# A change to a kernel

A Trainium2 kernel in raw Bass. Each change is traced through the code before it is run; then its result is given, and at the end why.

## The inputs

From the reference program:

~~~python
kernel_name = 'mk_metaformer_d1_conv_nchw256_r4_a75307'
~~~

The reference program's inputs, by name, type and shape:

~~~text
x: float32 [32, 64, 56, 56]
L0_conv_weight: float32 [64, 64, 3, 3]
L0_conv_gamma: float32 [64]
L0_conv_beta: float32 [64]
L0_ffn_Wr: float32 [64, 8]
L0_ffn_br: float32 [8]
L0_ffn_W1: float32 [8, 64, 64]
L0_ffn_b1: float32 [8, 64]
L0_ffn_g1: float32 [8, 64]
L0_ffn_be1: float32 [8, 64]
L0_ffn_m1: float32 [8, 64]
L0_ffn_v1: float32 [8, 64]
L0_ffn_W2: float32 [8, 64, 64]
L0_ffn_b2: float32 [8, 64]
L0_ffn_g2: float32 [8, 64]
L0_ffn_be2: float32 [8, 64]
L0_ffn_m2: float32 [8, 64]
L0_ffn_v2: float32 [8, 64]
L0_ffn_Wo: float32 [8, 64, 64]
L0_ffn_bo: float32 [8, 64]
~~~

## The kernel

This version passes the check below. Parts that the changes do not touch are left out, as marked.

~~~python
from contextlib import ExitStack
import concourse.bass as bass
from concourse import mybir
F32 = mybir.dt.float32
F32R = mybir.dt.float32r
F16 = mybir.dt.float16
BF16 = mybir.dt.bfloat16
I32 = mybir.dt.int32
ALU = mybir.AluOpType
ACT = mybir.ActivationFunctionType
AX = mybir.AxisListType
P = 128
B, C, H, W = 32, 64, 56, 56
E = 8
PAIRS = E // 2
RP = H // 2
KERNEL = 3
TAPS = KERNEL * KERNEL
GA = 4
KG = RP // GA
NA = KG * W
TWOS = B // 2
XRING = 2
SRING = 2
TILES = ((0, 0), (1, 1), (0, 1), (1, 0))
STEPS = 2
G = 4
BG = B // G
NG = BG * W
QUADS = E // 4
UNITS = G * QUADS
POINTS = 6
LN_EPS, BN1_EPS, BNF_EPS = 1e-5, 1e-5, 1e-3
EXP_MASK = 0x7F800000
SQRT2 = 2.0 ** 0.5
class Schedule:
    def __init__(self, t, x1, centre, power, var, root, square, inv, logits, gate, turn, wb):
        self.t, self.x1, self.centre, self.power = t, x1, centre, power
        self.var, self.root, self.square, self.inv = var, root, square, inv
        self.logits, self.gate, self.turn, self.wb = logits, gate, turn, wb
def metaformer_kernel(nc, x, cw, gamma, beta, Wr, br, W1, b1, g1, be1, m1, v1, W2, b2, g2, be2, m2, v2, Wo, bo, out):
    with ExitStack() as ctx:
        def sb(name, shape, dt, to=ctx):
            return to.enter_context(nc.sbuf_tensor(name, shape, dt))
        def sem(name):
            return ctx.enter_context(nc.semaphore(name))
# ... lines 47 to 50 left out
        centre64 = sb("centre64", [P, C], F32)
# ... lines 52 to 59 left out
        w1 = sb("w1", [P, E * C], F32)
# ... lines 61 to 71 left out
        OLD_MEAN, OLD, NEW, MEANS, MEAN, MINUS_MEAN = bn[:, 17:18], bn[:, 18:20], bn[:, 20:22], bn[:, 22:23], bn[:, 12:13], bn[:, 30:31]
# ... lines 73 to 85 left out
        xa = sb("xa", [P, XRING, 2, GA, NA], F32, early)
# ... lines 87 to 95 left out
        xc = sb("xc", [P, 2, STEPS, 2, NG], F32)
# ... lines 97 to 108 left out
        wb = sb("wb", [P, 2, PAIRS, 2, W], F32)
        gconst = sb("gconst", [P, 2, W], F32)
        rs_rows = nc.dram_tensor("rs_rows", [2, 2, STEPS, 2, NG], F32).ap()
        gate_rows = nc.dram_tensor("gate_rows", [2, E, 2, W], F32).ap()
        ps = ctx.enter_context(nc.psum_tensor("ps", [P, 8, 512], F32))
        L1_BANKS, L2_BANKS, ACC_BANKS, FIRST_BANKS = 0, (2, 4), 6, (4, 0)
# ... lines 115 to 121 left out
        f_act = sem("f_act")
        s_act = sem("s_act")
        s_pe = sem("s_pe")
        s_xa = [sem(f"s_xa{i}") for i in range(XRING)]
        a_centred = sem("a_centred")
        a_signed = sem("a_signed")
        a_conv = sem("a_conv")
        a_kept = sem("a_kept")
# ... lines 130 to 137 left out
        centre_done = sem("centre_done")
        xc_kept = sem("xc_kept")
# ... lines 140 to 150 left out
        c2_full = sem("c2_full")
        c2_done = sem("c2_done")
# ... lines 153 to 187 left out
        A_BANKS, CONV_BANKS = (0, 2), (4, 6)
        N_CW, N_W2, N_FFN = 4, 3, 29
        def xa_slot(m):
            return m % XRING
        N_XA = 64
        LATE = 2
        NEW_SHARE = LATE / TWOS
        FOLD_VAR = 3
        FOLD_ALL = 34
        HALVES = POINTS * UNITS
        STEADY = Schedule(
            t=(9, 15, 21, 27), x1=(16, 21, 36, 39), centre=(31, 43), power=(33, 45),
            var=52, root=54, square=56, inv=(58, 60), logits=85, gate=86, turn=89, wb=94)
        AHEAD = Schedule(
            t=(0, 0, 0, 0), x1=(0, 0, 0, 0), centre=(), power=(),
            var=3, root=3, square=3, inv=(3, 3), logits=5, gate=6, turn=7, wb=8)
        def places_at(when, h):
            return [g for g in range(len(when)) if when[g] == h]
        def body_of_chunks(chunk):
            for k in range(RP):
                chunk(k, k % 2, k == 0, min(RP - 1 - k, 2))
        def prep_point(prep, k, s, left, half):
            if left:
                prep(STEADY, k + 1, 1 - s, half + HALVES)
            if left > 1:
                prep(STEADY, k + 2, s, half)
        with nc.Block() as block:
            @block.sync
            def _(sp):
                for s in stored:
                    sp.sem_inc(s, 16)
                for h in range(2):
                    sp.dma_start(cwt[64 * h:64 * h + 64], cw).then_inc(s_cw, 16)
                    sp.dma_start(gb[64 * h:64 * h + 64, 0:1], gamma.rearrange("(c o) -> c o", o=1)).then_inc(s_cw, 16)
                def load_images(m):
                    if m >= XRING:
                        sp.wait_ge(a_centred, GA * (m - XRING) + GA)
                    for n in range(2):
                        for h in range(2):
                            xb = x[2 * m + (n ^ h), :, RP * h:RP * h + RP, :].rearrange("c k w -> c (k w)")
                            sp.dma_start(xa[64 * h:64 * h + 64, xa_slot(m), n].rearrange("p g e -> p (g e)"), xb).then_inc(s_xa[xa_slot(m)], 16)
                for m in range(TWOS):
                    load_images(m)
                def load_half(q, s, p):
                    images = slice(2 * BG * p, 2 * BG * p + 2 * BG)
                    for h in range(2):
                        sp.dma_start(xin[64 * h:64 * h + 64, s, images], x[images, :, RP * h + q, :].rearrange("b c w -> c b w")).then_inc(x_loaded[p], 16)
                sp.wait_ge(a_stats, 1)
                for q in range(2):
                    for p in range(STEPS):
                        if q:
                            sp.wait_ge(x_loaded[p], 32)
                        load_half(q, q, p)
                def spread_rs(q, s):
                    sp.wait_ge(rs_done, q + 1)
                    for h in range(2):
                        sp.dma_start(rs_rows[s, h].rearrange("p i n -> (p i) n"), rs[h:h + 97:32, :]).then_inc(rs_kept, 16)
                    sp.wait_ge(rs_kept, 32 * q)
                    for p in range(STEPS):
                        for h in range(2):
                            sp.dma_start(spread[64 * h:64 * h + 64, p],
                                         rs_rows[s, h, p:p + 1].broadcast_to([C, 2, NG])).then_inc(rb_loaded[p], 16)
                def spread_gates(q, s):
                    sp.wait_ge(wT_done, q + 1)
                    for a in range(2):
                        sp.dma_start(gate_rows[s, :, a], wT[E * a:E * a + E, :]).then_inc(gates_kept, 16)
                    sp.wait_ge(gates_kept, 32 * q)
                    for hi in range(2):
                        sp.dma_start(wb[64 * hi:64 * hi + 64, s].rearrange("p n a w -> p (n a w)"),
                                     gate_rows[s, PAIRS * hi:PAIRS * hi + PAIRS].rearrange("(o n) a w -> o (n a w)", o=1).broadcast_to([C, NG])).then_inc(wb_loaded, 16)
                def store(k, g):
                    images = slice(BG * g, BG * g + BG)
                    sp.wait_ge(sum_done, G * k + g + 1)
                    for h in range(2):
                        sp.dma_start(out[images, :, RP * h + k, :].rearrange("b c w -> c b w"),
                                     o[64 * h:64 * h + 64, images]).then_inc(stored[g], 16)
                def chunk(k, s, first, left):
                    if left > 1:
                        sp.wait_ge(x1g_done, G * k + 2)
                        load_half(k + 2, s, 0)
                    if not first:
                        store(k - 1, G - 1)
                    if left:
                        spread_rs(k + 1, 1 - s)
                    if left > 1:
                        sp.wait_ge(x1g_done, G * k + G)
                        load_half(k + 2, s, 1)
                    for g in range(G - 2):
                        store(k, g)
                    if left:
                        spread_gates(k + 1, 1 - s)
                    store(k, G - 2)
                    if not left:
                        store(k, G - 1)
                body_of_chunks(chunk)
                for s in stored:
                    sp.wait_ge(s, 32 * RP + 16)
            @block.gpsimd
            def _(pool):
# ... lines 287 to 291 left out
                nc.gpsimd.memset(var_ones[:], 0.0)
                pool.wait_ge(s_const, 2)
                nc.gpsimd.affine_select(out=ident[:], in_=ident[:], compare_op=ALU.not_equal, fill=1.0, base=0,
                                        pattern=[[-1, P]], channel_multiplier=1).then_inc(s_const, 1)
                for n, base in enumerate((0, C, -C)):
                    pool.wait_ge(s_const, 3 + n)
                    nc.gpsimd.affine_select(out=halves[:], in_=halves[:], compare_op=ALU.not_equal, fill=0.5, base=base,
                                            pattern=[[-1, P]], channel_multiplier=1).then_inc(s_const, 1)
                for h in range(2):
                    pool.wait_ge(s_const, 6 + h)
                    nc.gpsimd.memset(ones64[64 * h:64 * h + 64, 64 * h:64 * h + 64], 1.0 / C).then_inc(s_const, 1)
                for h in range(2):
                    pool.wait_ge(s_const, 8 + h)
                    nc.gpsimd.memset(var_ones[64 * h:64 * h + 64, h:h + 3:2], 1.0 / C).then_inc(s_const, 1)
                dma = pool.dma_start
                pool.wait_ge(a_centred, GA * 3)
                for i, vec in enumerate((g1, v1, g2, v2)):
                    dma(rows[:, i, :], vec.rearrange("(o e) h -> o (e h)", o=1).broadcast_to([P, E * C])).then_inc(s_ffn, 16)
                for i, vec in enumerate((g1, v1, b1, m1, be1)):
                    dma(cols[:, i, 0, :], vec.rearrange("(q two) h -> (two h) q", two=2), allow_slow_non_contiguous=True).then_inc(s_ffn, 16)
                for i, vec in enumerate((g2, v2, b2, m2, be2)):
                    for hi in range(2):
                        dma(cols[64 * hi:64 * hi + 64, i, 1, :], vec.rearrange("(t n) h -> t h n", t=2)[hi], allow_slow_non_contiguous=True).then_inc(s_ffn, 16)
                for hi in range(2):
                    dma(wraw[64 * hi:64 * hi + 64], W1.rearrange("e d h -> d e h")).then_inc(s_ffn, 16)
                    dma(wo[64 * hi:64 * hi + 64], Wo.rearrange("(t n) h c -> t h n c", t=2)[hi]).then_inc(s_ffn, 16)
                dma(gb[0:64, 1:2], beta.rearrange("(c o) -> c o", o=1)).then_inc(s_ffn, 16)
                dma(gb[64:128, 1:2], beta.rearrange("(c o) -> c o", o=1)).then_inc(s_ffn, 16)
                for hi in range(2):
                    dma(brb[:, hi, :], br.rearrange("(o e) -> o e", o=1).broadcast_to([W, E])).then_inc(s_ffn, 16)
                dma(w2raw[:], W2.rearrange("(q two) h k -> (two h) q k", two=2)).then_inc(s_w2, 16)
                pool.wait_ge(s_zero, 2)
                for hi in range(2):
                    dma(wr[64 * hi:64 * hi + 64, :], Wr).then_inc(s_ffn, 16)
                    dma(expert_const[E * hi:E * hi + E, 64 * hi:64 * hi + 64], bo).then_inc(s_w2, 16)
                T = nc.gpsimd
                count = [0]
                def step(ins):
                    count[0] += 1
                    ins.then_inc(f_pool, 1)
                    pool.wait_ge(f_pool, count[0])
                def inverse_root(var, first):
                    step(T.tensor_tensor(var, var, first, ALU.mult))
                    step(T.tensor_tensor(var, var, first, ALU.mult))
                    step(T.tensor_scalar(var, var, -0.5, 1.5, ALU.mult, ALU.add))
                    step(T.tensor_tensor(first, first, var, ALU.mult))
                def row(i):
                    return rows[:, i, :]
                def col(i):
                    return cols[:, i].rearrange("p a q -> p (a q)")
                pool.wait_ge(s_const, 10)
                pool.wait_ge(s_ffn, 16 * N_FFN)
                step(T.tensor_scalar(row(1), row(1), BNF_EPS, None, ALU.add))
                step(T.tensor_scalar(row(3), row(3), BNF_EPS, None, ALU.add))
# ... lines 346 to 370 left out
                def norm(q, s, p):
                    pool.wait_ge(rb_loaded[p], 32 * q)
                    nc.gpsimd.tensor_tensor(xc[:, s, p], xc[:, s, p], spread[:, p], ALU.mult).then_inc(u_done[p], 1)
                FEAT_STEPS = 3
                def feature(q, s):
                    for p in range(STEPS):
                        pool.wait_ge(u_done[p], q + 2)
                    pool.wait_ge(logits_done, q + 1)
                    nc.gpsimd.tensor_tensor(feat2[:], xc[:, s, 0], xc[:, s, 1], ALU.add).then_inc(p_feat, 1)
                    for n, half in enumerate((NG // 2, NG // 4)):
                        pool.wait_ge(p_feat, FEAT_STEPS * q - FEAT_STEPS + n + 1)
                        nc.gpsimd.tensor_tensor(feat2[:, :, 0:half], feat2[:, :, 0:half], feat2[:, :, half:2 * half], ALU.add).then_inc(p_feat, 1)
                    pool.wait_ge(p_feat, FEAT_STEPS * q)
                    nc.gpsimd.tensor_tensor(feat[:], feat2[:, :, 0:W], feat2[:, :, W:2 * W], ALU.add).then_inc(feat_done, 1)
                def add_const(k, s, g):
                    if g == 0:
                        pool.wait_ge(g_done, k + 1)
                    pool.wait_ge(stored[g], 32 * k + 16)
                    images = slice(BG * g, BG * g + BG)
                    nc.gpsimd.tensor_tensor(o[:, images, :], xin[:, s, images, :], gconst[:, s:s + 1, :].broadcast_to([P, BG, W]),
                                            ALU.add).then_inc(x1g_done, 1)
                def add_upper(k, g):
                    pool.wait_ge(upper_done, G * k + g + 2)
                    pool.wait_ge(out_done, G * k + g + 2)
                    og = o[:, BG * g:BG * g + BG, :].rearrange("p b w -> p (b w)")
                    nc.gpsimd.tensor_tensor(og, og, upper[:], ALU.add).then_inc(sum_done, 1)
                def chunk(k, s, first, left):
                    for g in range(G - 1):
                        add_const(k, s, g)
                    if not first:
                        add_upper(k - 1, G - 1)
                    add_const(k, s, G - 1)
                    add_upper(k, 0)
                    if left:
                        for p in range(STEPS):
                            norm(k + 1, 1 - s, p)
                        feature(k + 1, 1 - s)
                    add_upper(k, 1)
                    add_upper(k, 2)
                    if not left:
                        add_upper(k, G - 1)
                body_of_chunks(chunk)
            @block.tensor
            def _(pe):
# ... lines 415 to 421 left out
                                  start=True, stop=True)
                last.then_inc(s_pe, 1)
                def centre_images(m, turn, slot, g):
                    if g == 0:
                        pe.wait_ge(s_xa[slot], N_XA * turn + N_XA)
                    pe.wait_ge(a_signed, GA * m + g + 1)
                    pe.sem_inc(a_free, 1)
                    for low, high in TILES:
                        rows_ = slice(64 * low, 64 * low + 64)
                        last = mm(ps[64 * high:64 * high + 64, A_BANKS[g % 2] + low, 0:NA], centre64[rows_, :],
                                  xa[rows_, slot, low ^ high, g, :], start=True, stop=True)
                    last.then_inc(a_centred, 1)
                def conv_images(m, slot, g):
                    if g == 0:
                        pe.wait_ge(a_signed, GA * m + GA + 2)
                    pe.wait_ge(a_kept, GA * m + g + 1)
                    pe.sem_inc(a_free, 1)
                    for tap in range(TAPS):
                        ky, kx = tap // KERNEL, tap % KERNEL
                        for low, high in TILES:
                            rows_ = slice(64 * low, 64 * low + 64)
                            top = RP * high + KG * g + ky
                            last = mm(ps[64 * high:64 * high + 64, CONV_BANKS[g % 2] + low, 0:NA], convw[rows_, tap, :],
                                      sgn[rows_, slot, top:top + KG, kx:kx + W], start=(tap == 0), stop=(tap == TAPS - 1))
                    last.then_inc(a_conv, 1)
# ... lines 447 to 450 left out
                with pe.Fori(0, TWOS // 2 - 1) as r:
                    for i in range(2):
                        for g in range(GA):
                            centre_images(2 * r + (i + 1), r + i, 1 - i, g)
                            conv_images(2 * r + i, i, g)
                for m in (TWOS - 2, TWOS - 1):
                    for g in range(GA):
                        if m + 1 < TWOS:
                            centre_images(m + 1, (m + 1) // 2, 1, g)
                        conv_images(m, m % 2, g)
                pe.wait_ge(f_pool, FOLD_ALL)
                for a in range(2):
                    for n in range(PAIRS):
                        last = mm(ps[0:2 * E, L2_BANKS[0], C * a:C * a + C], c2sel[:, n, a, :], wo[:, n, :], start=(n == 0), stop=(n == PAIRS - 1))
                last.then_inc(c2_full, 1)
                pe.wait_ge(a_stats, TWOS + 1)
                mm(ps[:, 0, 0:1], halves[:], MEANS, start=True, stop=True).then_inc(s_pe, 1)
                pe.wait_ge(a_stats, TWOS + 2)
                mm(ps[:, 0, 1:2], halves_old[:], SQUARES[:, 0:1], start=True, stop=False)
                mm(ps[:, 0, 1:2], halves_new[:], SQUARES[:, 1:2], start=False, stop=True).then_inc(s_pe, 1)
                def layer1(k, s, u, i):
                    unit, g, q = UNITS * k + u, u // QUADS, u % QUADS + QUADS * i
                    pe.wait_ge(u_done[g // 2], k + 2)
                    if i:
                        pe.wait_ge(h_done[0], unit + 1)
                    elif not (isinstance(k, int) and k == 0 and u == 0):
                        pe.wait_ge(h_done[1], unit)
                    pe.sem_inc(l1_free, 1)
                    for two in range(2):
                        for ab in range(2):
                            half = slice(64 * ab, 64 * ab + 64)
                            last = mm(ps[64 * two:64 * two + 64, L1_BANKS + ab, 0:NG], w1[half, P * q + C * two:P * q + C * two + C],
                                      xc[half, s, g // 2, ab ^ (g % 2), :], start=True, stop=True)
                    last.then_inc(z1_full[i], 1)
                def layer2(k, u, ab, first, left):
                    unit, Q = UNITS * k + u, u % QUADS
                    if ab == 0:
                        for i in range(2):
                            pe.wait_ge(h_done[i], unit + 1)
                    pe.wait_ge(v_done[ab], unit + 1)
                    if ab == 0 and u == 0 and k:
                        pe.wait_ge(g_done, k + 1)
                    if ab == 0 and u == 1 and left:
                        pe.wait_ge(var_read, k + 2)
                    if ab == 1 and u == UNITS - 2 and left:
                        pe.wait_ge(logits_read, k + 2)
                    if ab == 0 and u == UNITS - 1 and left:
                        pe.wait_ge(wT_done, k + 2)
                    if ab == 1 and left > 1 and u in (5, 7):
                        pe.wait_ge(xc_kept, STEPS * k + 2 * STEPS + (1 if u == 5 else 2))
                    pe.sem_inc(l2_free, 1)
                    for low, i in ((0, 0), (1, 1), (0, 1), (1, 0)):
                        rows_ = slice(64 * low, 64 * low + 64)
                        last = mm(ps[64 * i:64 * i + 64, L2_BANKS[ab] + low, 0:NG], w2[rows_, Q + QUADS * i, :],
                                  h[rows_, u % 2, i, ab, :], start=True, stop=True)
                    last.then_inc(z2_full[ab], 1)
                def layer3(k, u, d):
                    unit, g, Q = UNITS * k + u, u // QUADS, u % QUADS
                    if d == 0:
                        for ab in range(2):
                            pe.wait_ge(v_done[ab], unit + 2)
                        if k == 0 and u == 0:
                            pe.wait_ge(g_done, 1)
# ... lines 514 to 523 left out
                def prep(at, q, s, h):
                    Y, Z = L2_BANKS
# ... lines 526 to 586 left out
                def chunk(k, s, first, left):
                    for u in range(UNITS):
                        following = (k, s, u + 1) if u + 1 < UNITS else (k + 1, 1 - s, 0)
                        before = (k, u - 1) if u else (k - 1, UNITS - 1)
                        some_follows = left or u + 1 < UNITS
                        some_before = u or not first
                        if some_follows:
                            layer1(*following, 0)
                        prep_point(prep, k, s, left, POINTS * u)
                        if u or not first:
                            layer2(k, u, 0, first, left)
                        prep_point(prep, k, s, left, POINTS * u + 1)
                        if some_before:
                            layer3(*before, 0)
                        prep_point(prep, k, s, left, POINTS * u + 2)
                        if some_follows:
                            layer1(*following, 1)
                        prep_point(prep, k, s, left, POINTS * u + 3)
                        layer2(k, u, 1, first, left)
                        prep_point(prep, k, s, left, POINTS * u + 4)
                        if some_before:
                            layer3(*before, 1)
                        prep_point(prep, k, s, left, POINTS * u + 5)
                    if not left:
                        for d in range(2):
                            layer3(k, UNITS - 1, d)
                def first_centre(p):
                    pe.wait_ge(x1_done, 2 * p + 2 + G)
                    for low, high in TILES:
                        rows_ = slice(64 * low, 64 * low + 64)
                        g = 2 * p + (low ^ high)
                        last = mm(ps[64 * high:64 * high + 64, FIRST_BANKS[p] + low, 0:NG], centre64[rows_, :],
                                  xin[rows_, 0, BG * g:BG * g + BG, :], start=True, stop=True)
                    last.then_inc(centre_done, 1)
                def first_deviations():
                    pe.wait_ge(rs_done, 1)
                    pe.wait_ge(xc_kept, 1)
                    for xy in range(2):
                        for p, high in TILES:
                            rows_ = slice(64 * p, 64 * p + 64)
                            last = mm(ps[64 * high:64 * high + 64, L2_BANKS[xy] + p, 0:NG], pick[rows_, xy, high, :], rs[rows_, :],
                                      start=True, stop=True)
                    last.then_inc(first_spread, 1)
                for p in range(STEPS):
                    first_centre(p)
                prep(AHEAD, 0, 0, AHEAD.var)
                first_deviations()
                for i in range(2):
                    layer1(0, 0, 0, i)
                prep(AHEAD, 0, 0, AHEAD.logits)
                layer2(0, 0, 0, True, RP - 1)
                prep(STEADY, 1, 1, STEADY.centre[0])
# ... lines 639 to 643 left out
            def _(act):
                for s, n in ((a_signed, 2), (a_kept, 2), (upper_done, 1)):
                    act.sem_inc(s, n)
                A = nc.scalar.activation
# ... lines 648 to 654 left out
                def sign_images(m, g):
                    if g == 0 and m >= SRING:
                        act.wait_ge(a_conv, GA * (m - SRING) + GA)
                    act.wait_ge(a_centred, GA * m + g + 1)
                    rows_ = sgn[:, m % SRING, 1:H + 1, 1:W + 1].rearrange("p (two k) w -> p two k w", two=2)
                    A(rows_[:, :, KG * g:KG * g + KG, :], ps[:, A_BANKS[g % 2]:A_BANKS[g % 2] + 2, 0:NA].rearrange("p a (k w) -> p a k w", w=W),
                      ACT.Sign).then_inc(a_signed, 1)
                def keep_images(m, g):
                    act.wait_ge(a_conv, GA * m + g + 1)
                    A(y[:, KG * g:KG * g + KG, 2 * m:2 * m + 2, :].rearrange("p k b w -> p b k w"),
                      ps[:, CONV_BANKS[g % 2]:CONV_BANKS[g % 2] + 2, 0:NA].rearrange("p b (k w) -> p b k w", w=W), ACT.Copy).then_inc(a_kept, 1)
                def fold_roots():
                    act.wait_ge(f_pool, FOLD_VAR)
                    count = 0
                    for var, first in ((rows[:, 1, :], tmp[:, 0, :]), (cols[:, 1], cols[:, 5]), (rows[:, 3, :], tmp[:, 1, :])):
                        A(first, var, ACT.Ln).then_inc(f_act, 1)
                        act.wait_ge(f_act, count + 1)
                        A(first, first, ACT.Exp, scale=-0.5).then_inc(f_act, 1)
                        count += 2
                act.wait_ge(s_zero, 2)
                for g in range(GA):
                    sign_images(0, g)
                for m in range(TWOS):
                    for g in range(GA):
                        if m + 1 < TWOS:
                            sign_images(m + 1, g)
                        keep_images(m, g)
                    if m == TWOS // 2:
                        fold_roots()
                act.preload_act_table_set("sqrt_and_others")
                act.wait_ge(a_stats, TWOS + 3)
                A(bn[:, 11:12], bn[:, 10:11], ACT.Sqrt).then_inc(s_act, 1)
                act.preload_act_table_set("natural_log_exp_and_others")
                def layer1_out(k, u, i):
                    unit, q = UNITS * k + u, u % QUADS + QUADS * i
                    act.wait_ge(z1_full[i], unit + 1)
                    if not (isinstance(k, int) and k == 0 and u == 0):
                        act.wait_ge(z2_full[1], unit)
                    A(h[:, u % 2, i], ps[:, L1_BANKS:L1_BANKS + 2, 0:NG], ACT.Relu, bias=bias[:, 0, q:q + 1]).then_inc(h_done[i], 1)
                def take_upper(k, g):
                    act.wait_ge(l3_done, UNITS * k + QUADS * g + QUADS + RING2)
                    if not (isinstance(k, int) and k == 0 and g == 0):
                        act.wait_ge(sum_done, G * k + g)
                    A(upper[:], ps[:, ACC_BANKS + 1, 0:NG], ACT.Copy).then_inc(upper_done, 1)
                def prep(at, q, s, h):
                    Y, Z = L2_BANKS
                    if h == at.gate:
                        act.wait_ge(gate_sub, q + 1)
                        A(gate_e[:], gate[:], ACT.Exp).then_inc(gate_exp, 1)
                    for p in places_at(at.centre, h):
                        act.wait_ge(centre_done, STEPS * q + p + 1)
                        A(xc[:, s, p], ps[:, Z:Z + 2, 0:NG], ACT.Copy).then_inc(xc_kept, 1)
                    for p in places_at(at.power, h):
                        act.wait_ge(xc_kept, STEPS * q + p + 1)
                        act.wait_ge(u_done[p], q + 1)
                        A(spread[:, p], xc[:, s, p], ACT.Square).then_inc(xc_done, 1)
                    for g in places_at(at.t, h):
                        act.wait_ge(x1_done, G * q + g + 1)
                        yq = y[:, q, BG * g:BG * g + BG, :] if isinstance(q, int) else \
                            y[:, bass.ds(q, 1), BG * g:BG * g + BG, :].rearrange("p o b w -> p (o b) w")
                        A(t[:, g].rearrange("p (b w) -> p b w", w=W), yq, ACT.Relu, bias=OFFSET1, scale=SCALE).then_inc(t_done, 1)
                    if h == at.var:
                        act.wait_ge(var_done, q + 1)
                        A(rs[:], ps[:, Y, 0:NG], ACT.Ln, bias=LN_EPS).then_inc(root_steps, 1)
                        A(vareps[:], ps[:, Y, 0:NG], ACT.Copy, bias=LN_EPS).then_inc(var_read, 1)
                    if h == at.root:
                        act.wait_ge(root_steps, 2 * q + 1)
                        A(rs[:], rs[:], ACT.Exp, scale=-0.5).then_inc(root_steps, 1)
                    if h == at.square:
                        act.wait_ge(root_steps, 2 * q + 2)
                        A(sq[:], rs[:], ACT.Square).then_inc(root_done, 1)
                    if h == at.turn:
                        act.wait_ge(wT_full, q + 1)
                        if at is AHEAD:
                            act.wait_ge(placed_done, q + 1)
                        A(wT[0:2 * E, :], ps[0:2 * E, Y if at is STEADY else ACC_BANKS, 0:W], ACT.Copy).then_inc(wT_done, 1)
                    if h == at.wb:
                        if at is AHEAD:
                            act.wait_ge(wb_full, 1)
                            A(wb[:, s].rearrange("p a b w -> p (a b w)"), ps[:, ACC_BANKS + 1, 0:NG], ACT.Copy).then_inc(wb_done, 1)
                        act.wait_ge(g_full, q + 1)
                        A(gconst[:, s, :], ps[:, Y if at is STEADY else ACC_BANKS, 0:W], ACT.Copy, bias=-1.0).then_inc(g_done, 1)
                def chunk(k, s, first, left):
                    for u in range(UNITS):
                        following = (k, u + 1) if u + 1 < UNITS else (k + 1, 0)
                        if u == 1 and not first:
                            take_upper(k - 1, G - 1)
                        elif u > 1 and u % QUADS == 1:
                            take_upper(k, u // QUADS - 1)
                        for i in range(2):
                            if left or u + 1 < UNITS:
                                layer1_out(*following, i)
                            for p in range(POINTS // 2):
                                prep_point(prep, k, s, left, POINTS * u + POINTS // 2 * i + p)
                    if not left:
                        take_upper(k, G - 1)
                act.wait_ge(s_bn, 1)
                prep(AHEAD, 0, 0, 0)
                for p in range(STEPS):
                    act.wait_ge(centre_done, p + 1)
                    bank = FIRST_BANKS[p]
                    A(spread[:, p], ps[:, bank:bank + 2, 0:NG], ACT.Square).then_inc(xc_done, 1)
                prep(AHEAD, 0, 0, AHEAD.var)
                for h_ in STEADY.t:
                    prep(STEADY, 1, 1, h_)
                for i in range(2):
                    layer1_out(0, 0, i)
                prep(AHEAD, 0, 0, AHEAD.gate)
                prep(STEADY, 1, 1, STEADY.centre[0])
                prep(AHEAD, 0, 0, AHEAD.turn)
                prep(STEADY, 1, 1, STEADY.power[0])
                prep(AHEAD, 0, 0, AHEAD.wb)
                prep(STEADY, 1, 1, STEADY.centre[1])
                prep(STEADY, 1, 1, STEADY.power[1])
                body_of_chunks(chunk)
            @block.vector
            def _(dve):
                V = nc.vector
# ... lines 773 to 780 left out
                def step(ins):
                    count[0] += 1
                    ins.then_inc(s_dve, 1)
                    dve.wait_ge(s_dve, count[0])
# ... lines 785 to 808 left out
                def image_stats(m, g):
                    dve.wait_ge(a_kept, GA * m + g + 3)
                    for b in range(2 * m, 2 * m + 2):
                        last = V.bn_stats(stats[:, b, g, :], y[:, KG * g:KG * g + KG, b, :])
                    if g == GA - 1:
                        last.then_inc(a_stats, 1)
# ... lines 815 to 820 left out
                def old_stats():
                    dve.wait_ge(a_stats, TWOS - LATE)
                    step(V.bn_aggr(OLD, stats[:, 0:2 * (TWOS - LATE)].rearrange("p b g s -> p (b g s)")))
                    step(V.tensor_scalar(OLD_MEAN, OLD[:, 0:1], 1.0 - NEW_SHARE, None, ALU.mult))
                    dve.wait_ge(s_ffn, 16 * N_FFN)
                    step(V.tensor_scalar(SW2, SW, SW, None, ALU.mult))
                    step(V.tensor_scalar(SWG, SW, gb[:, 0:1], None, ALU.mult))
                    step(V.tensor_scalar(BETA1, gb[:, 1:2], 1.0, None, ALU.add))
# ... lines 829 to 850 left out
                def layer2_out(k, s, u, ab):
                    unit, g, Q = UNITS * k + u, u // QUADS, u % QUADS
                    if u == 0 and ab == 0:
                        if k == 0:
                            dve.wait_ge(wb_done, 1)
                        else:
                            dve.wait_ge(wb_loaded, 32 * k)
                    dve.wait_ge(z2_full[ab], unit + 2)
                    if ab == 0:
                        dve.wait_ge(l3_done, unit + 1)
                    par = ab ^ (g % 2)
                    for d in range(2):
                        n = 2 * Q + d
                        last = V.scalar_tensor_tensor(out=v[:, u % 2, ab, d, :].rearrange("p (b w) -> p b w", w=W),
                                                      in0=ps[:, L2_BANKS[ab] + d, 0:NG].rearrange("p (b w) -> p b w", w=W), scalar=negb2[:, n:n + 1],
                                                      in1=wb[:, s, n, par:par + 1, :].broadcast_to([P, BG, W]),
                                                      op0=ALU.max, op1=ALU.mult)
                    last.then_inc(v_done[ab], 1)
                def add_out(k, g):
                    dve.wait_ge(l3_done, UNITS * k + QUADS * g + QUADS + RING2)
                    dve.wait_ge(x1g_done, G * k + g + 1)
                    og = o[:, BG * g:BG * g + BG, :].rearrange("p b w -> p (b w)")
                    V.tensor_tensor(og, ps[:, ACC_BANKS, 0:NG], og, ALU.add).then_inc(out_done, 1)
                GATE_STEPS, RS_STEPS = 4, 2
                def prep(at, q, s, h):
                    Y, Z = L2_BANKS
                    for g in places_at(at.x1, h):
                        if g % 2 == 0:
                            dve.wait_ge(x_loaded[g // 2], 32 * q + 32)
                        dve.wait_ge(t_done, G * q + g + 1)
                        xg = xin[:, s, BG * g:BG * g + BG, :]
                        V.scalar_tensor_tensor(out=xg, in0=t[:, g].rearrange("p (b w) -> p b w", w=W), scalar=2.0, in1=xg,
                                               op0=ALU.min, op1=ALU.add).then_inc(x1_done, 1)
                    if h == at.inv[0]:
                        dve.wait_ge(root_done, q + 1)
                        dve.wait_ge(var_read, q + 1)
                        V.tensor_tensor(sq[:], vareps[:], sq[:], ALU.mult).then_inc(d_rs, 1)
                    if h == at.inv[1]:
                        dve.wait_ge(d_rs, RS_STEPS * q + 1)
                        V.tensor_scalar(sq[:], sq[:], -0.5, 1.5, ALU.mult, ALU.add).then_inc(d_rs, 1)
                        dve.wait_ge(d_rs, RS_STEPS * q + 2)
                        V.tensor_tensor(rs[:], rs[:], sq[:], ALU.mult).then_inc(rs_done, 1)
                    if h == at.logits:
                        dve.wait_ge(logits_done, q + 2)
                        bank = Z if at is STEADY else ACC_BANKS
                        lower, higher = (ps[0:W, bank + i, 0:2 * E] for i in range(2))
                        flat = gate[:].rearrange("p a e -> p (a e)")
                        V.tensor_tensor(flat, lower, brb[:].rearrange("p a e -> p (a e)"), ALU.add).then_inc(d_gate, 1)
                        dve.wait_ge(d_gate, GATE_STEPS * q + 1)
                        V.tensor_tensor(flat, higher, flat, ALU.add).then_inc(logits_read, 1)
                    if h == at.gate:
                        dve.wait_ge(logits_read, q + 1)
                        V.tensor_reduce(gate_s[:, :, 0:1], gate[:], AX.X, ALU.max).then_inc(d_gate, 1)
                        dve.wait_ge(d_gate, GATE_STEPS * q + 2)
                        V.tensor_tensor(gate[:], gate[:], gate_s[:, :, 0:1].broadcast_to([W, 2, E]), ALU.subtract).then_inc(gate_sub, 1)
                        dve.wait_ge(gate_exp, q + 1)
                        V.tensor_reduce(gate_s[:, :, 0:1], gate_e[:], AX.X, ALU.add).then_inc(d_gate, 1)
                        dve.wait_ge(d_gate, GATE_STEPS * q + 3)
                        V.reciprocal(gate_s[:, :, 1:2], gate_s[:, :, 0:1]).then_inc(d_gate, 1)
                        dve.wait_ge(d_gate, GATE_STEPS * q + 4)
                        V.tensor_tensor(gate_w[0:W, 0:2 * E].rearrange("p (a e) -> p a e", a=2), gate_e[:],
                                        gate_s[:, :, 1:2].broadcast_to([W, 2, E]), ALU.mult).then_inc(gate_done, 1)
                    if h == at.turn and at is AHEAD:
                        dve.wait_ge(wT_full, q + 1)
                        V.tensor_tensor(placed[:], ps[0:C, ACC_BANKS:ACC_BANKS + 1, 0:W].broadcast_to([C, 2 * PAIRS, W]),
                                        own_place[:].rearrange("p n a -> p (n a)").rearrange("p (j o) -> p j o", o=1).broadcast_to([C, 2 * PAIRS, W]),
                                        ALU.mult).then_inc(placed_done, 1)
                def chunk(k, s, first, left):
                    for u in range(UNITS):
                        if u == 1 and not first:
                            add_out(k - 1, G - 1)
                        elif u > 1 and u % QUADS == 1:
                            add_out(k, u // QUADS - 1)
                        prep_point(prep, k, s, left, POINTS * u)
                        layer2_out(k, s, u, 0)
                        for p in range(1, POINTS - 1):
                            prep_point(prep, k, s, left, POINTS * u + p)
                        layer2_out(k, s, u, 1)
                    if not left:
                        add_out(k, G - 1)
                prep(AHEAD, 0, 0, 0)
                dve.wait_ge(c2_full, 1)
                V.tensor_tensor(expert_const[0:2 * E, :], expert_const[0:2 * E, :], ps[0:2 * E, L2_BANKS[0], 0:P], ALU.add).then_inc(c2_done, 1)
                for p in range(STEPS):
                    dve.wait_ge(xc_done, p + 1)
                    bank = FIRST_BANKS[p]
                    V.tensor_copy(xc[:, 0, p], ps[:, bank:bank + 2, 0:NG]).then_inc(xc_kept, 1)
                prep(AHEAD, 0, 0, AHEAD.var)
                dve.wait_ge(first_spread, 1)
                dve.wait_ge(xc_kept, STEPS)
                Y, Z = L2_BANKS
                for p in range(STEPS):
                    V.tensor_tensor(xc[:, 0, p], xc[:, 0, p], ps[:, Y + p:Z + p + 1:Z - Y, 0:NG], ALU.mult).then_inc(u_done[p], 1)
                for p in range(STEPS):
                    dve.wait_ge(u_done[p], 2)
# ... lines 946 to 953 left out
                prep(STEADY, 1, 1, STEADY.x1[2])
                prep(AHEAD, 0, 0, AHEAD.turn)
                prep(STEADY, 1, 1, STEADY.x1[3])
                body_of_chunks(chunk)
_INS = ["x", "L0_conv_weight", "L0_conv_gamma", "L0_conv_beta", "L0_ffn_Wr", "L0_ffn_br", "L0_ffn_W1", "L0_ffn_b1",
        "L0_ffn_g1", "L0_ffn_be1", "L0_ffn_m1", "L0_ffn_v1", "L0_ffn_W2", "L0_ffn_b2", "L0_ffn_g2", "L0_ffn_be2",
        "L0_ffn_m2", "L0_ffn_v2", "L0_ffn_Wo", "L0_ffn_bo"]
def kernel(**inputs):
# ... lines 962 to 966 left out
    for name in _INS:
        a = _np.ascontiguousarray(inputs[name])
        arrays[f"in_{name}"] = a
        args.append(nc.dram_tensor(f"in_{name}", a.shape, mybir.dt.from_np(a.dtype), kind="ExternalInput").ap())
    args.append(nc.dram_tensor("out", (B, C, H, W), F32, kind="ExternalOutput").ap())
# ... lines 972 to 975 left out
~~~

## The check

Each version is built for the chip and then run in the instruction-level simulator with its race detector on. The run must end, and the outputs must be finite and agree with the reference within bounds. A version can fail by a data race, a semaphore race, a deadlock, NaN or inf, wrong values, a read of memory that it has not written, or a refusal by the build. The simulator fills memory that was never written with NaN and refuses most reads of bytes that still belong to an earlier tile.

## Change 1, to the kernel above

~~~diff
--- before.py
+++ after.py
@@ -122,7 +122,7 @@
         f_act = sem("f_act")
         s_act = sem("s_act")
         s_pe = sem("s_pe")
-        s_xa = [sem(f"s_xa{i}") for i in range(XRING)]
+        s_xa = [[sem(f"s_xa{i}_{j}") for j in range(2)] for i in range(XRING)]
         a_centred = sem("a_centred")
         a_signed = sem("a_signed")
         a_conv = sem("a_conv")
@@ -198,6 +198,7 @@
         STEADY = Schedule(
             t=(9, 15, 21, 27), x1=(16, 21, 36, 39), centre=(31, 43), power=(33, 45),
             var=52, root=54, square=56, inv=(58, 60), logits=85, gate=86, turn=89, wb=94)
+        LOGITS_BETWEEN = -1
         AHEAD = Schedule(
             t=(0, 0, 0, 0), x1=(0, 0, 0, 0), centre=(), power=(),
             var=3, root=3, square=3, inv=(3, 3), logits=5, gate=6, turn=7, wb=8)
@@ -220,12 +221,15 @@
                     sp.dma_start(cwt[64 * h:64 * h + 64], cw).then_inc(s_cw, 16)
                     sp.dma_start(gb[64 * h:64 * h + 64, 0:1], gamma.rearrange("(c o) -> c o", o=1)).then_inc(s_cw, 16)
                 def load_images(m):
-                    if m >= XRING:
-                        sp.wait_ge(a_centred, GA * (m - XRING) + GA)
-                    for n in range(2):
-                        for h in range(2):
-                            xb = x[2 * m + (n ^ h), :, RP * h:RP * h + RP, :].rearrange("c k w -> c (k w)")
-                            sp.dma_start(xa[64 * h:64 * h + 64, xa_slot(m), n].rearrange("p g e -> p (g e)"), xb).then_inc(s_xa[xa_slot(m)], 16)
+                    for j in range(2):
+                        if m >= XRING:
+                            sp.wait_ge(a_centred, GA * (m - XRING) + GA // 2 * j + GA // 2)
+                        for n in range(2):
+                            for h in range(2):
+                                top = RP * h + RP // 2 * j
+                                xb = x[2 * m + (n ^ h), :, top:top + RP // 2, :].rearrange("c k w -> c (k w)")
+                                sp.dma_start(xa[64 * h:64 * h + 64, xa_slot(m), n, GA // 2 * j:GA // 2 * j + GA // 2].rearrange("p g e -> p (g e)"),
+                                             xb).then_inc(s_xa[xa_slot(m)][j], 16)
                 for m in range(TWOS):
                     load_images(m)
                 def load_half(q, s, p):
@@ -304,8 +308,10 @@
                     pool.wait_ge(s_const, 8 + h)
                     nc.gpsimd.memset(var_ones[64 * h:64 * h + 64, h:h + 3:2], 1.0 / C).then_inc(s_const, 1)
                 dma = pool.dma_start
-                pool.wait_ge(a_centred, GA * 3)
+                def behind(m):
+                    pool.wait_ge(a_centred, GA * m + GA)
                 for i, vec in enumerate((g1, v1, g2, v2)):
+                    behind(2 + i)
                     dma(rows[:, i, :], vec.rearrange("(o e) h -> o (e h)", o=1).broadcast_to([P, E * C])).then_inc(s_ffn, 16)
                 for i, vec in enumerate((g1, v1, b1, m1, be1)):
                     dma(cols[:, i, 0, :], vec.rearrange("(q two) h -> (two h) q", two=2), allow_slow_non_contiguous=True).then_inc(s_ffn, 16)
@@ -313,12 +319,14 @@
                     for hi in range(2):
                         dma(cols[64 * hi:64 * hi + 64, i, 1, :], vec.rearrange("(t n) h -> t h n", t=2)[hi], allow_slow_non_contiguous=True).then_inc(s_ffn, 16)
                 for hi in range(2):
+                    behind(6 + hi)
                     dma(wraw[64 * hi:64 * hi + 64], W1.rearrange("e d h -> d e h")).then_inc(s_ffn, 16)
                     dma(wo[64 * hi:64 * hi + 64], Wo.rearrange("(t n) h c -> t h n c", t=2)[hi]).then_inc(s_ffn, 16)
                 dma(gb[0:64, 1:2], beta.rearrange("(c o) -> c o", o=1)).then_inc(s_ffn, 16)
                 dma(gb[64:128, 1:2], beta.rearrange("(c o) -> c o", o=1)).then_inc(s_ffn, 16)
                 for hi in range(2):
                     dma(brb[:, hi, :], br.rearrange("(o e) -> o e", o=1).broadcast_to([W, E])).then_inc(s_ffn, 16)
+                behind(8)
                 dma(w2raw[:], W2.rearrange("(q two) h k -> (two h) q k", two=2)).then_inc(s_w2, 16)
                 pool.wait_ge(s_zero, 2)
                 for hi in range(2):
@@ -422,8 +430,8 @@
                                   start=True, stop=True)
                 last.then_inc(s_pe, 1)
                 def centre_images(m, turn, slot, g):
-                    if g == 0:
-                        pe.wait_ge(s_xa[slot], N_XA * turn + N_XA)
+                    if g % (GA // 2) == 0:
+                        pe.wait_ge(s_xa[slot][g // (GA // 2)], N_XA * turn + N_XA)
                     pe.wait_ge(a_signed, GA * m + g + 1)
                     pe.sem_inc(a_free, 1)
                     for low, high in TILES:
@@ -451,20 +459,28 @@
                 with pe.Fori(0, TWOS // 2 - 1) as r:
                     for i in range(2):
                         for g in range(GA):
+                            conv_images(2 * r + i, i, g)
                             centre_images(2 * r + (i + 1), r + i, 1 - i, g)
-                            conv_images(2 * r + i, i, g)
                 for m in (TWOS - 2, TWOS - 1):
                     for g in range(GA):
+                        conv_images(m, m % 2, g)
                         if m + 1 < TWOS:
                             centre_images(m + 1, (m + 1) // 2, 1, g)
-                        conv_images(m, m % 2, g)
                 pe.wait_ge(f_pool, FOLD_ALL)
                 for a in range(2):
                     for n in range(PAIRS):
                         last = mm(ps[0:2 * E, L2_BANKS[0], C * a:C * a + C], c2sel[:, n, a, :], wo[:, n, :], start=(n == 0), stop=(n == PAIRS - 1))
                 last.then_inc(c2_full, 1)
+                def keep_warm(steps):
+                    for _ in range(steps):
+                        for low, high in TILES:
+                            rows_ = slice(64 * low, 64 * low + 64)
+                            mm(ps[64 * high:64 * high + 64, ACC_BANKS + low, 0:NG // 2], centre64[rows_, :], w1[rows_, 0:NG // 2], start=True, stop=True)
+                pe.wait_ge(a_kept, GA * TWOS + 2)
+                keep_warm(4)
                 pe.wait_ge(a_stats, TWOS + 1)
                 mm(ps[:, 0, 0:1], halves[:], MEANS, start=True, stop=True).then_inc(s_pe, 1)
+                keep_warm(2)
                 pe.wait_ge(a_stats, TWOS + 2)
                 mm(ps[:, 0, 1:2], halves_old[:], SQUARES[:, 0:1], start=True, stop=False)
                 mm(ps[:, 0, 1:2], halves_new[:], SQUARES[:, 1:2], start=False, stop=True).then_inc(s_pe, 1)
@@ -496,6 +512,8 @@
                         pe.wait_ge(logits_read, k + 2)
                     if ab == 0 and u == UNITS - 1 and left:
                         pe.wait_ge(wT_done, k + 2)
+                    if ab == 1 and k == 0 and u == 0:
+                        pe.wait_ge(xc_kept, 2 * STEPS)
                     if ab == 1 and left > 1 and u in (5, 7):
                         pe.wait_ge(xc_kept, STEPS * k + 2 * STEPS + (1 if u == 5 else 2))
                     pe.sem_inc(l2_free, 1)
@@ -627,12 +645,18 @@
                             last = mm(ps[64 * high:64 * high + 64, L2_BANKS[xy] + p, 0:NG], pick[rows_, xy, high, :], rs[rows_, :],
                                       start=True, stop=True)
                     last.then_inc(first_spread, 1)
+                keep_warm(10)
                 for p in range(STEPS):
                     first_centre(p)
+                keep_warm(2)
                 prep(AHEAD, 0, 0, AHEAD.var)
+                keep_warm(9)
                 first_deviations()
-                for i in range(2):
-                    layer1(0, 0, 0, i)
+                keep_warm(3)
+                layer1(0, 0, 0, 0)
+                keep_warm(2)
+                layer1(0, 0, 0, 1)
+                keep_warm(1)
                 prep(AHEAD, 0, 0, AHEAD.logits)
                 layer2(0, 0, 0, True, RP - 1)
                 prep(STEADY, 1, 1, STEADY.centre[0])
@@ -676,10 +700,10 @@
                     sign_images(0, g)
                 for m in range(TWOS):
                     for g in range(GA):
+                        keep_images(m, g)
                         if m + 1 < TWOS:
                             sign_images(m + 1, g)
-                        keep_images(m, g)
-                    if m == TWOS // 2:
+                    if m == TWOS - 5:
                         fold_roots()
                 act.preload_act_table_set("sqrt_and_others")
                 act.wait_ge(a_stats, TWOS + 3)
@@ -744,6 +768,8 @@
                         for i in range(2):
                             if left or u + 1 < UNITS:
                                 layer1_out(*following, i)
+                            if first and u == 0 and i == 1:
+                                prep(STEADY, 1, 1, STEADY.power[1])
                             for p in range(POINTS // 2):
                                 prep_point(prep, k, s, left, POINTS * u + POINTS // 2 * i + p)
                     if not left:
@@ -760,12 +786,9 @@
                 for i in range(2):
                     layer1_out(0, 0, i)
                 prep(AHEAD, 0, 0, AHEAD.gate)
-                prep(STEADY, 1, 1, STEADY.centre[0])
                 prep(AHEAD, 0, 0, AHEAD.turn)
+                prep(AHEAD, 0, 0, AHEAD.wb)
                 prep(STEADY, 1, 1, STEADY.power[0])
-                prep(AHEAD, 0, 0, AHEAD.wb)
-                prep(STEADY, 1, 1, STEADY.centre[1])
-                prep(STEADY, 1, 1, STEADY.power[1])
                 body_of_chunks(chunk)
             @block.vector
             def _(dve):
@@ -865,6 +888,8 @@
                                                       in0=ps[:, L2_BANKS[ab] + d, 0:NG].rearrange("p (b w) -> p b w", w=W), scalar=negb2[:, n:n + 1],
                                                       in1=wb[:, s, n, par:par + 1, :].broadcast_to([P, BG, W]),
                                                       op0=ALU.max, op1=ALU.mult)
+                        if d == 0 and ab == 0 and u == UNITS - 2 and k + 1 < RP:
+                            prep(STEADY, k + 1, 1 - s, LOGITS_BETWEEN)
                     last.then_inc(v_done[ab], 1)
                 def add_out(k, g):
                     dve.wait_ge(l3_done, UNITS * k + QUADS * g + QUADS + RING2)
@@ -890,7 +915,7 @@
                         V.tensor_scalar(sq[:], sq[:], -0.5, 1.5, ALU.mult, ALU.add).then_inc(d_rs, 1)
                         dve.wait_ge(d_rs, RS_STEPS * q + 2)
                         V.tensor_tensor(rs[:], rs[:], sq[:], ALU.mult).then_inc(rs_done, 1)
-                    if h == at.logits:
+                    if h == (LOGITS_BETWEEN if at is STEADY else at.logits):
                         dve.wait_ge(logits_done, q + 2)
                         bank = Z if at is STEADY else ACC_BANKS
                         lower, higher = (ps[0:W, bank + i, 0:2 * E] for i in range(2))
@@ -915,6 +940,10 @@
                         V.tensor_tensor(placed[:], ps[0:C, ACC_BANKS:ACC_BANKS + 1, 0:W].broadcast_to([C, 2 * PAIRS, W]),
                                         own_place[:].rearrange("p n a -> p (n a)").rearrange("p (j o) -> p j o", o=1).broadcast_to([C, 2 * PAIRS, W]),
                                         ALU.mult).then_inc(placed_done, 1)
+                def keep_centred(p):
+                    dve.wait_ge(centre_done, STEPS + p + 1)
+                    bank = L2_BANKS[1]
+                    V.tensor_copy(xc[:, 1, p], ps[:, bank:bank + 2, 0:NG]).then_inc(xc_kept, 1)
                 def chunk(k, s, first, left):
                     for u in range(UNITS):
                         if u == 1 and not first:
@@ -923,6 +952,8 @@
                             add_out(k, u // QUADS - 1)
                         prep_point(prep, k, s, left, POINTS * u)
                         layer2_out(k, s, u, 0)
+                        if first and u == 0:
+                            keep_centred(1)
                         for p in range(1, POINTS - 1):
                             prep_point(prep, k, s, left, POINTS * u + p)
                         layer2_out(k, s, u, 1)
@@ -954,6 +985,7 @@
                 prep(STEADY, 1, 1, STEADY.x1[2])
                 prep(AHEAD, 0, 0, AHEAD.turn)
                 prep(STEADY, 1, 1, STEADY.x1[3])
+                keep_centred(0)
                 body_of_chunks(chunk)
 _INS = ["x", "L0_conv_weight", "L0_conv_gamma", "L0_conv_beta", "L0_ffn_Wr", "L0_ffn_br", "L0_ffn_W1", "L0_ffn_b1",
         "L0_ffn_g1", "L0_ffn_be1", "L0_ffn_m1", "L0_ffn_v1", "L0_ffn_W2", "L0_ffn_b2", "L0_ffn_g2", "L0_ffn_be2",
~~~

### Trace

1. Hunks in order.
 - `s_xa` becomes one semaphore per slot and half.
 - `LOGITS_BETWEEN = -1` is a new name.
 - `load_images` moves 14 rows per half, with waits on `a_centred`.
 - Pool gains `behind(m)` waits before its weight loads.
 - `centre_images` waits per half.
 - The PE loops put `conv_images` before `centre_images`, and ACT puts `keep_images` before `sign_images`.
 - `keep_warm` matmuls write banks 6 and 7, reading `centre64` and `w1`.
 - `layer2` gains a wait on `xc_kept`.
 - `fold_roots` moves to m = 11.
 - ACT drops both `centre` copies for q=1 and moves `power[0]` and `power[1]`.
 - DVE gains `keep_centred(0)` and `keep_centred(1)`, reading banks 4 and 5 into `xc[:, 1, p]`.
 - The DVE logits read moves between d=0 and d=1 of `layer2_out`.

2. Image loads. KG = 7 and NA = 392, so rows `RP // 2 * j` = 0 or 14 hold g = 0,1 or 2,3. The destination slice `GA // 2 * j` matches, with 784 elements on each side. Each half posts 4 DMAs × 16 = 64, which equals `N_XA`. First trip: centre(0,0) waits 64 on half 0, and g=2 waits 64 on half 1. For r=3, i=1: m=8, slot 0, turn 4, wait 320, and images 0,2,4,6,8 give 5×64. The last, m=15, has turn 7 and waits 512. Can a later turn fill an earlier count? Load m waits `a_centred` ≥ 4(m-2)+2j+2, after the PE passed that half's wait and finished g=2j+1. That line also closes the overwrite question.

3. Pool waits. `behind(2)` is 12, the old value; `behind(8)` is 36, out of 64 in all. Does ACT block first? `fold_roots` at the end of m=11 waits `f_pool` ≥ 3, which needs `s_ffn` and hence a_centred 36. By then ACT has run signs of m up to 12, so centres through m=8 are complete. No printed line of the centre or conv path waits for Pool's weight loads.

4. Swapped order. `a_signed` and `a_kept` start at 2. PE conv(0,0) needs a_signed 6, met by the four prologue signs. centre(1,0) needs 5. conv(0,2) needs a_kept 3, keep(0,0), which ACT runs after a_conv 1. centre(1,2) needs a_signed 7, sign(1,0), which needs centre(1,0). conv(1,0) needs a_signed 10, sign(1,3), after centre(1,3). sign(2,0) needs a_conv 4, conv(0,3), already behind it. At m=14 the pairs continue, and m=15 has only conv and keep. No cycle appears, and `sgn` slot reuse keeps its `a_conv` wait.

5. `keep_warm`. Banks 6 and 7 were the odd-g conv banks. `a_kept` ≥ 66 equals 2 + 64, so every keep has finished before the first write. The shape is 224 columns inside one bank, and each bank keeps one row tile (`ACC_BANKS + low`), as the Trainium skill's tensor-engine and PSUM pages ask of row tiles that run at the same time. Afterwards ACT and DVE printed accesses use banks 0 to 5 until AHEAD logits in banks 6 and 7, which the PE issues after `keep_warm(1)`; matmuls complete in program order. `w1`: its fold is presumably in the omitted Pool lines and is not guessed at. The PE has passed `f_pool` ≥ FOLD_ALL, the only printed wait between a fold and `layer1`'s reading of `w1`.

6. Logits on DVE. HALVES is 48, so 85 was u=6, point 1, just after `layer2_out(6,0)`. It now sits between its d=0 and d=1, so `v_done[0]` for unit 6 comes later. Does the PE need that increment first? PE order is layer2(6,0), point 37 logits, then layer3(5,0), which waits only for unit 5. The logits target is banks 4 and 5, drained by `layer2_out(5,1)`. Pool's `feature` follows `add_upper(k,0)`, which needs add_out(k,0) at u=3. layer2(6,1) still waits `logits_read` ≥ k+2. With h=-1 no `places_at` entry or other branch matches, `last` is not overwritten, and k=27 is excluded by `k + 1 < RP`. `gate` reuse is covered, since DVE waited the previous `gate_exp`. The omitted PE prep could hold another wait.

7. `xc_kept` counts. DVE posts 1 and 2 for q=0, then 3 and 4 through `keep_centred`. ACT's next posts are for q=2 at point 31, after ACT itself waited 4 in `power[1]`. So 5 cannot come before 4, and no wait has two possible meeting increments.

8. Progress at the start of the chunks. DVE runs x1[2], turn, x1[3], then keep_centred(0) with centre_done ≥ 3, then layer2_out(0,0,0), then keep_centred(1) with centre_done ≥ 4. ACT runs gate, turn, wb, then power[0] on xc_kept 3; `wb_done`, which layer2_out(0,0,0) needs, precedes that wait. In the chunk, layer1_out(0,1,0) and (0,1,1) need only layer1 on the PE, then power[1] needs xc_kept 4. PE layer2(0,0,1) waits 4 itself, after both layer1 calls. Var for q=1 is at point 52, u=0 point 4, later than power[1] in ACT's order and later than layer2(0,0,1) on the PE. No cycle.

9. Who protects banks 4 and 5? For layer2(0,0,1) it is the new line `pe.wait_ge(xc_kept, 2 * STEPS)`. For centre[1] of q=1, which overwrites centre[0], the PE needs something beyond x1_done, since DVE finishes x1[3] before keep_centred(0). Before the change, ACT copied centre[0] ahead of `wT_done`, so a chain through turn could have given that order without an explicit wait. The issuing lines and the PE prep branch are partly left out, so whether an `xc_kept` wait stands there cannot be read. This stays the open point. If that wait exists it is met: keep_centred(0) needs only centre[0], and the PE must pass turn before centre[1] anyway, because x1[3] follows DVE's `wT_full` wait.

10. Operands and later readers. `keep_centred` takes one PSUM input, [128, 2, 448] fp32, into an equal SBUF slice, legal on VectorE. ACT's `power` reads it after xc_kept. Pool's norm of `xc[:, 1, p]` follows `rb_loaded`, behind rs_done, var and both powers. `spread[:, p]` is written only after u_done[p] ≥ 2.

11. Weighing. No printed line gives a certain fault. The riskiest access is `V.tensor_copy(xc[:, 1, p], ...)` on banks 4 and 5. For p=1 it is closed by the new `xc_kept` wait in `layer2`; for p=0 the closing line is unprinted. Were it missing, a PSUM race between the PE and DVE would be met first. The forecast is a pass, with that race as the main alternative.

Verdict before the run: it passes the check (chance of passing: 68 in 100).

### Result

The version passed the check.

## Why change 1 passed

A near version failed with a data race:

~~~text
PsumBankConflict: PSUM bank conflict (core 0): DVE READ(ps) and the earlier PE WRITE(ps) both use PSUM bank 2, partitions 0-31, and nothing orders them: the earlier instruction is PE instruction #2662 and engine DVE is only synchronized with PE instructions through #2625.
Prior Instruction I-3010 :  PE Matmult out=[dt.float32@ps_set+1024:[[4096, 64], [1, 224]]] in=[dt.float32@w1_set:[[512, 64], [1, 224]], dt.float32@centre64_set:[[64, 64], [1, 64]]] start_tensor_calc=True stop_tensor_calc=True tile_size=(64, 64) tile_position=(0, 0) 
[cut]
~~~

From that version to this one (the hunks that bear on the fault; 17 others are left out):

~~~diff
--- before.py
+++ after.py
@@ -464,14 +472,14 @@
                         last = mm(ps[0:2 * E, L2_BANKS[0], C * a:C * a + C], c2sel[:, n, a, :], wo[:, n, :], start=(n == 0), stop=(n == PAIRS - 1))
                 last.then_inc(c2_full, 1)
-                def keep_warm(steps, bank):
+                def keep_warm(steps):
                     for _ in range(steps):
                         for low, high in TILES:
                             rows_ = slice(64 * low, 64 * low + 64)
-                            mm(ps[64 * high:64 * high + 64, bank + low, 0:NG // 2], centre64[rows_, :], w1[rows_, 0:NG // 2], start=True, stop=True)
-                SPARE = 2
-                keep_warm(7, SPARE)
+                            mm(ps[64 * high:64 * high + 64, ACC_BANKS + low, 0:NG // 2], centre64[rows_, :], w1[rows_, 0:NG // 2], start=True, stop=True)
+                pe.wait_ge(a_kept, GA * TWOS + 2)
+                keep_warm(4)
                 pe.wait_ge(a_stats, TWOS + 1)
                 mm(ps[:, 0, 0:1], halves[:], MEANS, start=True, stop=True).then_inc(s_pe, 1)
-                keep_warm(2, SPARE)
+                keep_warm(2)
                 pe.wait_ge(a_stats, TWOS + 2)
                 mm(ps[:, 0, 1:2], halves_old[:], SQUARES[:, 0:1], start=True, stop=False)
@@ -636,15 +646,16 @@
                                       start=True, stop=True)
                     last.then_inc(first_spread, 1)
-                keep_warm(10, SPARE)
+                keep_warm(10)
                 for p in range(STEPS):
                     first_centre(p)
-                keep_warm(2, ACC_BANKS)
+                keep_warm(2)
                 prep(AHEAD, 0, 0, AHEAD.var)
-                keep_warm(9, ACC_BANKS)
+                keep_warm(9)
                 first_deviations()
+                keep_warm(3)
                 layer1(0, 0, 0, 0)
-                keep_warm(2, ACC_BANKS)
+                keep_warm(2)
                 layer1(0, 0, 0, 1)
-                keep_warm(2, ACC_BANKS)
+                keep_warm(1)
                 prep(AHEAD, 0, 0, AHEAD.logits)
                 layer2(0, 0, 0, True, RP - 1)
~~~

The easiest place to break is the new `keep_warm` matmuls, whose results nobody reads but whose bank somebody else may own.

The near version used `SPARE = 2`. Bank 2 is `L2_BANKS[0]`, where the PE leaves the `c2sel` by `wo` product. DVE reads it later through `ps[0:2 * E, L2_BANKS[0], 0:P]`, with `c2_full` as that read's own wait. The message's offset +1024 is bank 2 (512 fp32 each) and its `in` is `w1` with `centre64`, so the write is a warm-up; the DVE read is likely that `expert_const` add, since the message is cut. PE #2662 is 37 after #2625. That fits the tile (0, 0) matmul opening the tenth group of `keep_warm(10, SPARE)`, counted from the third `s_pe` matmul. The earlier `SPARE` calls also write over the unread product, which the message does not report.

The passing version writes `ACC_BANKS + low`, banks 6 and 7. Their last convolution readers are `keep_images`, closed by `pe.wait_ge(a_kept, GA * TWOS + 2)`: 66 = 2 + 64. The next printed use there is the AHEAD gate work, issued later on the PE. The rule is the PSUM page's: engines must be ordered per bank and quadrant; the message applies it.

On a chip. No chip run of this version is shown, and a pass in the simulator leaves that open.

The trace in hindsight. Step 5 decided it: banks 6 and 7 are free once `a_kept` reaches 66, and no printed ACT or DVE access touches them before the AHEAD logits. It did not mention that bank 2 still held the unread c2 product, which is why bank 2 fails. Step 9 rested on left-out PE `prep` lines; the pass settles for this simulator that centre[1] of q=1 is ordered behind `keep_centred(0)`. Steps 5 and 6 also leaned on unprinted Pool fold and PE `prep` code, and the pass showed no fault there. The counts 320, 512, 36, 66 and 37 recompute.

To carry over. When dummy matmuls are added to keep the PE busy, list for their target bank the last pending reader on every engine, including a result produced earlier and read late, and find the wait that orders it before the first dummy write.
